# A change to a kernel

A Trainium2 kernel in Tile. Each change is traced through the code before it is run; then its result is given, and at the end why.

## The inputs

From the reference program:

~~~python
kernel_name = 'mk_conv_attn_hybrid_d4_conv_nchw256_a631f3'
~~~

The reference program's inputs, by name, type and shape:

~~~text
x: float32 [2, 256, 32, 32]
L0_conv_Wq: float32 [256, 256]
L0_conv_bq: float32 [256]
L0_conv_Wk: float32 [256, 256]
L0_conv_bk: float32 [256]
L0_conv_Wv: float32 [256, 256]
L0_conv_bv: float32 [256]
L0_conv_Wo: float32 [256, 256]
L0_conv_bo: float32 [256]
L1_conv_gn_w: float32 [256]
L1_conv_gn_b: float32 [256]
L1_conv_w_in: float32 [1536, 256]
L1_conv_w_out: float32 [256, 512]
L1_conv_b_out: float32 [256]
L2_attn_w_qkv: float32 [768, 256]
L2_attn_b_qkv: float32 [768]
L2_attn_rel_pos: float32 [8, 127]
L2_attn_w_out: float32 [256, 256]
L2_attn_b_out: float32 [256]
L2_ffn_Wr: float32 [256, 8]
L2_ffn_br: float32 [8]
L2_ffn_ln_g: float32 [8, 256]
L2_ffn_ln_b: float32 [8, 256]
L2_ffn_W1: float32 [8, 256, 1024]
L2_ffn_b1: float32 [8, 1024]
L2_ffn_W2: float32 [8, 1024, 256]
L2_ffn_b2: float32 [8, 256]
L3_attn_Wt: float32 [256, 32]
L3_attn_Wx: float32 [256, 32]
L3_attn_bh: float32 [32]
L3_attn_Wa: float32 [32, 1]
L3_attn_ba: float32 [1]
L3_ffn_gate_w: float32 [256, 8]
L3_ffn_gate_b: float32 [8]
L3_ffn_W1: float32 [8, 256, 512]
L3_ffn_b1: float32 [8, 512]
L3_ffn_W2: float32 [8, 512, 256]
L3_ffn_b2: float32 [8, 256]
~~~

## The kernel

This version passes the check below. Parts that the changes do not touch are left out, as marked.

~~~python
from contextlib import ExitStack
import numpy as np
import concourse.bacc as bacc
import concourse.bass as bass
import concourse.tile as tile
from concourse import mybir
from concourse._compat import with_exitstack
from concourse.bass_utils import run_bass_kernel_spmd
from concourse.masks import make_identity
F32 = mybir.dt.float32
BF16 = mybir.dt.bfloat16
I32 = mybir.dt.int32
# ... lines 13 to 15 left out
AX = mybir.AxisListType
PSUM = bass.MemoryType.PSUM
P = 128
B, C, N = 2, 256, 1024
T = B * N
NT = T // P
CC = C // P
CH = 512
NCH = T // CH
WIN = 64
SHIFT = WIN // 2
E = 8
MASKED = -1.0e30
SAFE = 50.0
# ... lines 30 to 32 left out
def broadcast(ap, shape):
    return ap.unsqueeze(len(shape) - 1).to_broadcast(shape)
class Stack:
    def __init__(self, ctx, tc, ins, out):
        self.tc, self.nc, self.ins, self.out = tc, tc.nc, ins, out
        nc = self.nc
        self.const = ctx.enter_context(tc.tile_pool(name="const", bufs=1))
        self.small = ctx.enter_context(tc.tile_pool(name="small", bufs=4))
        self.ident = self.const.tile([P, P], F32, name="ident")
        make_identity(nc, self.ident)
        self.ones = self.const.tile([P, P], F32, name="ones")
        nc.gpsimd.memset(self.ones, 1.0)
        self.halves = self.const.tile([P, P], BF16, name="halves")
        nc.gpsimd.memset(self.halves, 0.0)
# ... lines 47 to 52 stand in the diff
        if view is not None:
            src = src.rearrange(view, **kw)
        t = pool.tile(list(shape or src.shape), F32, name=f"sb_{name}")
        (engine or self.nc.sync).dma_start(out=t, in_=src)
        return t
    def load_row(self, pool, name):
        src = self.ins[name]
        t = pool.tile([P, src.shape[0]], F32, name=f"sb_{name}")
        self.nc.scalar.dma_start(out=t, in_=src.partition_broadcast(P))
        return t
    def rsqrt(self, var, eps):
        nc = self.nc
        n = var.shape[1]
        t = self.small.tile([P, n], F32, name="rs_t", tag=f"rs_t{n}")
        nc.vector.tensor_scalar(t, var, eps, None, ALU.add)
        nc.scalar.activation(t, t, AF.Sqrt)
        r = self.small.tile([P, n], F32, name="rs_r", tag=f"rs_r{n}")
        nc.vector.reciprocal(r, t)
        return r
    def layer_norm(self, dst, src, eps):
        nc = self.nc
        st = self.small.tile([P, NT, 6], F32, name="ln_st", bufs=2)
        mv = self.small.tile([P, NT, 2], F32, name="ln_mv", bufs=2)
# ... lines 76 to 79 left out
        for i in range(NT):
            nc.vector.tensor_scalar(
                dst[:, i, :], src[:, i, :], mv[:, i, 0:1], rs[:, i : i + 1], ALU.subtract, ALU.mult
            )
    def to_channels(self, dst, src, psum):
        nc = self.nc
        for g in range(NT // 4):
            for c in range(CC):
                ps = psum.tile([P, 4, P], F32, name="tr")
                for k in range(4):
                    nc.tensor.transpose(ps[:, k, :], src[:, 4 * g + k, c * P : (c + 1) * P], self.ident)
                to = dst[:, c, g * 4 * P : (g + 1) * 4 * P].rearrange("p (k t) -> p k t", k=4)
                if c % 2:
                    nc.scalar.copy(to, ps)
                else:
                    nc.vector.tensor_copy(to, ps)
    def attention(self, chunks, pools, group):
        nc = self.nc
        p_t, p_o, p_r, sb = pools
        steps = [(c, j) for c in chunks for j in range(c["n"])]
        weights = {}
        def score(n):
# ... lines 102 to 107 left out
            nc.scalar.activation(e, ps, AF.Exp)
# ... lines 109 to 117 left out
        def accumulate(n):
# ... lines 119 to 121 left out
            e = weights.pop(n)
# ... lines 123 to 131 left out
        def divide(c):
            ps = p_r.tile([P, CH], F32, name="ps_row")
            for r in range(2):
                nc.tensor.matmul(
                    ps[64 * r : 64 * r + 64, :], lhsT=self.ones[:, 0:64], rhs=c["sum"][:, r, :],
# ... lines 137 to 139 left out
            nc.vector.reciprocal(den, ps)
            nc.vector.tensor_tensor(c["o"](), c["po"], den, ALU.mult)
        todo = {}
        later = lambda at, *fs: todo.setdefault(at, []).extend(fs)
        at = 0
# ... lines 145 to 154 left out
        for g in range(-1, at + 2):
# ... lines 156 to 161 left out
            for f in todo.pop(g, []):
                f()
    def attention_pools(self, ctx, group):
        pool = lambda name, bufs: ctx.enter_context(self.tc.tile_pool(name=name, bufs=bufs, space=PSUM))
        sb = ctx.enter_context(self.tc.tile_pool(name="att_sb", bufs=2))
        n = (3, 1, 1) if group > 2 else (2, 2, 2)
        return *(pool(name, k) for name, k in zip(("p_t", "p_o", "p_r"), n)), sb
    def squares(self, sb, p_r, src, to):
        nc = self.nc
        n = src.shape[1]
        sq = sb.tile([P, n], BF16, name="sq", tag=f"sq{n}", bufs=2)
        nc.gpsimd.tensor_tensor(sq, src, src, ALU.mult)
        for j in range(n // CH):
            ps = p_r.tile([P, CH], F32, name="ps_row")
            nc.tensor.matmul(ps, lhsT=self.halves, rhs=sq[:, j * CH : (j + 1) * CH], start=True, stop=True)
            nc.vector.tensor_reduce(to[:, j : j + 1], ps, AX.X, ALU.max)
    def bound(self, p_r, qs, ks, at):
        nc = self.nc
        m = self.small.tile([P, 2], F32, name="bd_m")
        nc.vector.tensor_reduce(m[:, 0:1], qs, AX.X, ALU.max)
        nc.vector.tensor_reduce(m[:, 1:2], ks, AX.X, ALU.max)
        ps = p_r.tile([1, 2, P], F32, name="ps_bd", tag="ps_row")
        for r in range(2):
            nc.tensor.transpose(ps[:, r, :], m[:, r : r + 1], self.ident)
        one = self.small.tile([1, 2], F32, name="bd_one")
        nc.vector.tensor_reduce(one, ps, AX.X, ALU.max)
# ... lines 188 to 198 stand in the diff
            w = ctx.enter_context(tc.tile_pool(name="l0_w", bufs=1))
            big = ctx.enter_context(tc.tile_pool(name="l0_big", bufs=1))
            wq, wv = (self.load(w, n, "(c p) o -> p c o", p=P) for n in ("wq", "wv"))
            wk = w.tile([P, CC, 4, 2, 64], F32, name="sb_wk2")
            for c in range(CC):
                for r in range(2):
                    nc.scalar.dma_start(
                        out=wk[:, c, :, r, :],
                        in_=self.ins["wk"][c * P : (c + 1) * P].rearrange("p (h d) -> p h d", d=64),
                    )
            wo = self.load(w, "wo", "(c p) o -> p c o", p=P)
            bq, bk, bo = (self.load(w, n) for n in ("bq", "bk2", "bo"))
            bv = self.load_row(w, "bv")
# ... lines 212 to 214 left out
            with tc.tile_pool(name="l0_xn", bufs=1) as xp, tc.tile_pool(
                name="l0_ps", bufs=4, space=PSUM
            ) as psum:
                xn = self.group_norm0(xp, psum, xT)
                def project(to, weight, bias, scale, t):
                    ps = psum.tile([P, CH], F32, name="ps_qk", tag="ps_row")
                    for c in range(CC):
                        nc.tensor.matmul(
                            ps, lhsT=weight(c), rhs=xn[:, c, t * CH : (t + 1) * CH],
                            start=(c == 0), stop=(c == CC - 1),
                        )
                    nc.vector.tensor_scalar(to[:, t * CH : (t + 1) * CH], ps, bias, scale, ALU.add, ALU.mult)
                for t in range(NCH):
                    for h in range(4):
                        project(
# ... lines 230 to 232 left out
                    for o in range(CC):
                        project(
                            q[:, o, :], lambda c: wq[:, c, o * P : (o + 1) * P], bq[:, o : o + 1], 0.125, t
                        )
                    for i in range(t * CH // P, (t + 1) * CH // P):
                        ps = psum.tile([P, C], F32, name="ps_v", tag="ps_row")
# ... lines 239 to 250 left out
            qs = big.tile([P, CC * NCH], F32, name="qs")
            ks = big.tile([P, 4 * NCH], F32, name="ks")
# ... lines 253 to 262 left out
            def chunk(t, o):
                def prepare():
                    if o == 0:
                        outs[t] = sb.tile([P, CC, CH], F32, name="oT")
# ... lines 267 to 277 left out
            chunks = [chunk(t, o) for t in range(NCH) for o in range(CC)]
            chunks[0]["extras"] = [
                *(lambda o=o: self.squares(sb, p_r, q[:, o, :], qs[:, o * NCH : (o + 1) * NCH]) for o in range(CC)),
                *(lambda h=h: self.squares(sb, p_r, k[:, h, :], ks[:, h * NCH : (h + 1) * NCH]) for h in range(4)),
# ... lines 282 to 284 left out
    def group_norm0(self, xp, psum, xT):
# ... lines 286 to 305 left out
        mean, var = self.pool_stats(xp, psum, mv, lambda ps, r: nc.tensor.matmul(
# ... lines 307 to 339 left out
    def group_norm1(self, w, psum, xT):
        nc = self.nc
        whole = w.tile([P, P], F32, name="whole")
        nc.gpsimd.memset(whole, 1.0 / C)
# ... lines 344 to 351 left out
        def average(ps, rows):
            for o in range(CC):
                for c in range(CC):
                    nc.tensor.matmul(
                        ps[:, o * B : (o + 1) * B], lhsT=whole, rhs=rows[:, c * B : (c + 1) * B],
                        start=(c == 0), stop=(c == CC - 1),
                    )
        mean, var = self.pool_stats(w, psum, mv, average)
        return mean, self.rsqrt(var, 1e-5)
    def layer1(self, xT, w_in, w_out, gn_w, gn_b, b_out):
        tc, nc = self.tc, self.nc
        HEADS, HID = 8, 512
        PAIRS = HEADS // 2
        with ExitStack() as ctx:
            w = ctx.enter_context(tc.tile_pool(name="l1_w", bufs=1))
            big = ctx.enter_context(tc.tile_pool(name="l1_big", bufs=1))
            qk = ctx.enter_context(tc.tile_pool(name="l1_qk", bufs=3))
# ... lines 369 to 371 left out
            xn, v, oT, q, k = {}, {}, {}, {}, {}
            qs = w.tile([P, B * PAIRS * 2], F32, name="qs")
            ks = w.tile([P, B * PAIRS * 2], F32, name="ks")
            def image(b):
                xn[b] = big.tile([P, CC, N], F32, name="xn", bufs=2)
                for c in range(CC):
                    j = c * B + b
                    nc.vector.tensor_scalar(
                        xn[b][:, c, :], xT[:, c, b * N : (b + 1) * N],
                        mean[:, j : j + 1], rs[:, j : j + 1], ALU.subtract, ALU.mult,
                    )
                    nc.vector.tensor_scalar(
                        xn[b][:, c, :], xn[b][:, c, :], gn_w[:, c : c + 1], gn_b[:, c : c + 1],
                        ALU.mult, ALU.add,
                    )
                v[b] = big.tile([P, N // P, HID], F32, name="v", bufs=2)
                oT[b] = big.tile([P, PAIRS, N], F32, name="oT")
                for i in range(N // P):
# ... lines 390 to 395 left out
                    nc.scalar.copy(v[b][:, i, :], ps)
            def heads(b, pair):
                for part, to, scale, sums in ((0, q, 0.125, qs), (1, k, 1.0, ks)):
                    to[b, pair] = qk.tile([P, N], F32, name="qh" if part == 0 else "kh")
                    for t in range(N // CH):
# ... lines 401 to 407 left out
                        nc.scalar.activation(to[b, pair][:, t * CH : (t + 1) * CH], ps, AF.Copy, scale=scale)
# ... lines 409 to 412 left out
            def output(b):
                for t in range(N // CH):
                    for o in range(CC):
                        ps = p_r.tile([P, CH], F32, name="ps_row")
                        for c in range(PAIRS):
                            nc.tensor.matmul(
                                ps, lhsT=w_out[:, c, o * P : (o + 1) * P],
                                rhs=oT[b][:, c, t * CH : (t + 1) * CH],
# ... lines 421 to 423 left out
                        nc.vector.scalar_tensor_tensor(x, ps, b_out[:, o : o + 1], x, ALU.add, ALU.add)
            def chunk(b, pair, t):
# ... lines 426 to 435 left out
                cols = slice(t * CH, (t + 1) * CH)
                return {
                    "prepare": prepare,
                    "n": N // P,
                    "q": lambda: q[b, pair][:, cols],
                    "k": lambda j: [
                        k[b, pair][64 * r : 64 * r + 64, j * P : (j + 1) * P] for r in range(2)
                    ],
                    "v": lambda j: [v[b][:, j, (2 * pair + r) * 64 : (2 * pair + r + 1) * 64] for r in range(2)],
                    "o": lambda: oT[b][:, pair, cols],
                    "finish": finish,
                    "extras": [lambda: measure(b, pair)] if t == 0 else [],
                }
            self.attention(
                [chunk(b, p, t) for b in range(B) for p in range(PAIRS) for t in range(N // CH)], pools, 2
            )
# ... lines 452 to 462 stand in the diff
            b_v, b_out = self.load_row(w, "b_v"), self.load_row(w, "wa_b_out")
            rel = self.ins["rel_pos"]
            turned = w.tile([P, H, WIN], F32, name="turned")
            bias = w.tile([P, H, WIN], F32, name="bias")
            last = w.tile([P, H, WIN], F32, name="last")
            for r in range(2):
                nc.sync.dma_start(
                    out=turned[WIN * r : WIN * (r + 1)],
                    in_=bass.AP(rel.tensor, rel.offset, [[1, WIN], [2 * WIN - 1, H], [1, WIN]]),
                )
            nc.vector.tensor_copy(bias, turned[:, :, ::-1])
# ... lines 474 to 558 stand in the diff
                nc.gpsimd.tensor_tensor(t[:, i, :], t[:, i, :], y, ALU.add)
            scores(0)
            for i in range(NT):
# ... lines 562 to 567 stand in the diff
        ctx = ExitStack()
        tmp = ctx.enter_context(self.tc.tile_pool(name="dp_tmp", bufs=1))
        iota = lambda t, pattern, base, by: nc.gpsimd.iota(
            t, pattern=pattern, base=base, channel_multiplier=by, allow_small_or_imprecise_dtypes=True
        )
        self.iota_lo = tl("lo", [P, P])
        iota(self.iota_lo, [[1, P]], 0, 0)
        self.iota_hi = tl("hi", [P, HALVES])
        iota(self.iota_hi, [[1, HALVES]], 0, 0)
        self.iota_block = tl("block", [1, BLOCKS])
        iota(self.iota_block, [[1, BLOCKS]], 0, 0)
        self.partition = tl("partition", [P, 1])
        iota(self.partition, [[0, 1]], 0, 1)
        self.spare = tl("spare", [P, HALVES])
        iota(self.spare, [[P, HALVES]], P + 2 * T, 1)
        self.number = tl("number", [P, 2, NT])
        iota(self.number, [[NT, 2], [1, NT]], 1, 0)
        before = tmp.tile([P, P], F32, name="dp_before")
# ... lines 586 to 589 left out
        self.before = tl("before_bf", [P, P], BF16)
        nc.vector.tensor_copy(self.before, before)
        d = tmp.tile([P, P + E], I32, name="dp_d")
        iota(d, [[1, P + E]], 0, -1)
        low = tmp.tile([P, P + E], I32, name="dp_low")
        nc.vector.tensor_scalar(low, d, E - 1, None, ALU.bitwise_and)
        same = tmp.tile([P, P + E], F32, name="dp_same")
# ... lines 597 to 599 left out
        self.earlier = tl("earlier", [P, P + E], BF16)
        nc.vector.tensor_tensor(self.earlier, same, later, ALU.mult)
        self.ones_bf = tl("ones", [P, P], BF16)
        nc.vector.memset(self.ones_bf, 1.0)
        self.one_e = tl("one_e", [P, E])
        nc.vector.memset(self.one_e, 1.0)
        ctx.close()
    def route(self, pool, psum, uT, wr, br, normalise):
        nc = self.nc
        shape = [P, NT, E]
        tl = lambda name, s=shape: pool.tile(s, F32, name=name)
        ps = psum.tile(shape, F32, name="ps_router", tag="tr")
        for i in range(NT):
            for c in range(CC):
                nc.tensor.matmul(
                    ps[:, i, :], lhsT=uT[:, c, i * P : (i + 1) * P], rhs=wr[:, c, :],
                    start=(c == 0), stop=(c == CC - 1),
                )
        rank = tl("rank", [P, E])
# ... lines 619 to 621 left out
        over_tokens = lambda a: a.unsqueeze(1).to_broadcast(shape)
        one = tl("rt_one", [P, NT])
        lg, p, eq, h0, h1 = (tl(f"rt_{n}") for n in ("lg", "p", "eq", "h0", "h1"))
        top = tl("rt_top", [P, 2, NT])
        nc.vector.tensor_tensor(lg, ps, over_tokens(br), ALU.add)
        nc.vector.tensor_reduce(one, lg, AX.X, ALU.max)
        nc.vector.tensor_tensor(lg, lg, broadcast(one, shape), ALU.subtract)
        nc.scalar.activation(lg, lg, AF.Exp)
        nc.vector.tensor_reduce(one, lg, AX.X, ALU.add)
        nc.vector.reciprocal(one, one)
        nc.vector.tensor_tensor(p, lg, broadcast(one, shape), ALU.mult)
        left = p
        for k, hot in enumerate((h0, h1)):
            nc.vector.tensor_reduce(top[:, k, :], left, AX.X, ALU.max)
            nc.vector.tensor_tensor(eq, left, broadcast(top[:, k, :], shape), ALU.is_equal)
            nc.vector.tensor_tensor(eq, eq, over_tokens(rank), ALU.mult)
            nc.vector.tensor_reduce(one, eq, AX.X, ALU.max)
            nc.vector.tensor_tensor(hot, over_tokens(rank), broadcast(one, shape), ALU.is_equal)
            if hot is h0:
                nc.vector.scalar_tensor_tensor(lg, hot, -2.0, p, ALU.mult, ALU.add)
                left = lg
        if normalise:
            nc.vector.tensor_tensor(one, top[:, 0, :], top[:, 1, :], ALU.add)
            nc.vector.reciprocal(one, one)
            nc.vector.tensor_tensor(top, top, one.unsqueeze(1).to_broadcast([P, 2, NT]), ALU.mult)
        return (h0, h1), top
    def dispatch(self, pool, psum, hots):
        nc = self.nc
        tl = lambda name, shape, dtype=F32: pool.tile(shape, dtype, name=f"dp_{name}")
        W = NT * E
        flat = lambda a: a.rearrange("p i e -> p (i e)")
        chosen = tl("chosen", [P, W], BF16)
        nc.vector.tensor_tensor(chosen, flat(hots[0]), flat(hots[1]), ALU.add)
        ps = psum.tile([P, 1], F32, name="ps_count", tag="tr")
        nc.tensor.matmul(ps, lhsT=chosen, rhs=self.ones_bf[:, 0:1], start=True, stop=True)
        count = tl("count", [P, P], BF16)
        nc.vector.tensor_scalar(count, self.ones_bf, ps, None, ALU.mult)
        ps = psum.tile([P, W + E], F32, name="ps_place", tag="tr")
# ... lines 660 to 662 left out
        blocks = tl("blocks", [P, E], I32)
        nc.vector.tensor_scalar(blocks, ps[:, W:], float(BLOCK - 1), None, ALU.add)
        nc.vector.tensor_scalar(blocks, blocks, BLOCK.bit_length() - 1, None, ALU.arith_shift_right)
        number, end, base = (tl(n, [P, E]) for n in ("number", "end", "base"))
        nc.vector.tensor_copy(number, blocks)
        nc.vector.tensor_tensor_scan(end, self.one_e, number, 0.0, ALU.mult, ALU.add)
        nc.vector.tensor_tensor(base, end, number, ALU.subtract)
        nc.vector.tensor_scalar(base, base, float(BLOCK), 1.0, ALU.mult, ALU.add)
        shape = [P, NT, E]
        place = tl("place", shape)
        nc.vector.tensor_tensor(
            place, ps[:, 0:W].rearrange("p (i e) -> p i e", e=E), base.unsqueeze(1).to_broadcast(shape), ALU.add
        )
        slot = tl("slot", [P, 2, NT])
# ... lines 677 to 706 left out
        spare, row = tl("spare", [P, HALVES]), tl("row", [P, HALVES])
# ... lines 708 to 722 left out
    def experts(self, t, rows, slots, top, w1, w2, hid, scaled, finish=lambda g: None):
# ... lines 724 to 728 left out
        with ExitStack() as ctx:
            wp = ctx.enter_context(tc.tile_pool(name="ex_w", bufs=2))
            sb = ctx.enter_context(tc.tile_pool(name="ex_sb", bufs=2))
# ... lines 732 to 814 left out
    def additive_attention(self, t, u, uT):
        tc, nc = self.tc, self.nc
        U, R = 32, 4
        with ExitStack() as ctx:
            w = ctx.enter_context(tc.tile_pool(name="aa_w", bufs=1))
            sb = ctx.enter_context(tc.tile_pool(name="aa_sb", bufs=2))
# ... lines 821 to 832 left out
            J, M = 4, U // R
# ... lines 834 to 836 left out
            for r in range(R):
                rows = slice(r * U, (r + 1) * U)
# ... lines 839 to 843 left out
            with tc.tile_pool(name="aa_ps", bufs=2, space=PSUM) as psum:
                for g in range(NCH):
                    for n in ("wt", "wx"):
# ... lines 847 to 857 left out
                        for r in range(R):
                            rows = slice(r * U, (r + 1) * U)
# ... lines 860 to 864 left out
            p_t = ctx.enter_context(tc.tile_pool(name="aa_t", bufs=1, space=PSUM))
            p_v = ctx.enter_context(tc.tile_pool(name="aa_v", bufs=2, space=PSUM))
            def scores(i, between):
                keys = kT[:, (i // (N // P)) * N : (i // (N // P) + 1) * N]
                pe = p_e.tile([P, 2, CH], F32, name="ps_e")
                for m in range(M):
                    for j in range(J):
                        h = sb.tile([P, 2, CH], F32, name="th", bufs=6)
                        nc.scalar.activation(
                            h, keys.rearrange("p (a b) -> p a b", a=2), AF.Tanh,
                            bias=qb[:, i, j * M + m : j * M + m + 1],
                        )
                        for a in range(2):
                            nc.tensor.matmul(
                                pe[U * j : U * (j + 1), a, :], lhsT=pick[:, m, :], rhs=h[:, a, :],
                                start=(m == 0), stop=(m == M - 1),
                            )
                    if m == 0:
                        between()
                return pe
            def softmax(pe):
                m, nb, s, rec = (self.small.tile([P, 1], F32, name=f"aa_{n}") for n in ("m", "nb", "s", "rec"))
# ... lines 887 to 893 left out
            def values(i, p, rec):
                b = i // (N // P)
                pt = p_t.tile([P, N // P, P], F32, name="ps_pt")
                for j in range(N // P):
                    nc.tensor.transpose(pt[:, j, :], p[:, j * P : (j + 1) * P], self.ident)
                ptT = sb.tile([P, N // P, P], F32, name="ptT")
                nc.vector.tensor_copy(ptT, pt)
                av = p_v.tile([P, C], F32, name="ps_v")
                for j in range(N // P):
                    nc.tensor.matmul(
                        av, lhsT=ptT[:, j, :], rhs=u[:, b * (N // P) + j, :],
                        start=(j == 0), stop=(j == N // P - 1),
                    )
                nc.vector.scalar_tensor_tensor(t[:, i, :], av, rec, t[:, i, :], ALU.mult, ALU.add)
# ... lines 908 to 914 left out
    def run(self):
        tc, nc, ins = self.tc, self.nc, self.ins
        with ExitStack() as ctx:
            with tc.tile_pool(name="xT", bufs=1, side="right") as xp:
# ... lines 919 to 929 left out
                with tc.tile_pool(name="tok_ps", bufs=4, space=PSUM) as psum:
                    for i in range(NT):
                        ps = psum.tile([P, CC, P], F32, name="tr")
                        for c in range(CC):
                            nc.tensor.transpose(ps[:, c, :], xT[:, c, i * P : (i + 1) * P], self.ident)
                        to = t[:, i, :].rearrange("p (c d) -> p c d", c=CC)
# ... lines 936 to 939 left out
            tok2 = ctx.enter_context(tc.tile_pool(name="tok2", bufs=1))
            u = tok2.tile([P, NT, C], F32, name="u")
            uT = tok2.tile([P, CC, T], F32, name="uT")
            def norm(src=t, dst=u, dstT=uT):
                self.layer_norm(dst, src, 1e-5)
                with tc.tile_pool(name="norm_ps", bufs=3, space=PSUM) as psum:
# ... lines 946 to 948 left out
            def store(src):
                rows = tc.dram_tile([T, C], F32, name="rows")
# ... lines 951 to 958 left out
            with ExitStack() as l2:
# ... lines 960 to 962 left out
                with tc.tile_pool(name="rt_ps", bufs=1, space=PSUM) as psum:
                    hots, top = self.route(w, psum, uT, wr, br, True)
                    self.layer_norm(u, u, 1e-5)
                    rows = store(u)
# ... lines 967 to 971 left out
            with ExitStack() as l3:
# ... lines 973 to 975 left out
                rows = store(u)
                with tc.tile_pool(name="rt_ps", bufs=1, space=PSUM) as psum:
# ... lines 978 to 981 left out
                def finish(g):
                    b, at = g * CH // N, g * CH % N
                    for c in range(CC):
# ... lines 985 to 991 left out
                        to = self.out[b, c * P : (c + 1) * P, :]
# ... lines 993 to 997 left out
class General(Stack):
    def attention(self, chunks, pools):
        nc = self.nc
        p_s, p_t, p_o, p_r, sb = pools
# ... lines 1002 to 1057 left out
    def attention_pools(self, ctx):
        pool = lambda name, bufs: ctx.enter_context(self.tc.tile_pool(name=name, bufs=bufs, space=PSUM))
        sb = ctx.enter_context(self.tc.tile_pool(name="att_sb", bufs=2))
        return pool("p_s", 3), pool("p_t", 2), pool("p_o", 2), pool("p_r", 1), sb
    def layer0(self, xT):
        tc, nc = self.tc, self.nc
        with ExitStack() as ctx:
            w = ctx.enter_context(tc.tile_pool(name="l0_w", bufs=1))
            big = ctx.enter_context(tc.tile_pool(name="l0_big", bufs=1))
# ... lines 1067 to 1075 left out
            with tc.tile_pool(name="l0_xn", bufs=1) as xp, tc.tile_pool(
# ... lines 1077 to 1149 left out
            def chunk(t, h):
                def prepare():
                    if h == 0:
                        outs[t] = sb.tile([P, CC, CH], F32, name="oT")
# ... lines 1154 to 1162 left out
            self.attention([chunk(t, h) for t in range(NCH) for h in range(4)], pools)
    def layer1(self, xT, w_in, w_out, gn_w, gn_b, b_out):
        tc, nc = self.tc, self.nc
        HEADS, HID = 8, 512
        with ExitStack() as ctx:
            w = ctx.enter_context(tc.tile_pool(name="l1_w", bufs=1))
            big = ctx.enter_context(tc.tile_pool(name="l1_big", bufs=1))
            qk = ctx.enter_context(tc.tile_pool(name="l1_qk", bufs=3))
            whole = w.tile([P, P], F32, name="whole")
            nc.gpsimd.memset(whole, 1.0 / C)
# ... lines 1173 to 1182 left out
            def average(ps, rows):
                for o in range(CC):
                    for c in range(CC):
                        nc.tensor.matmul(
                            ps[:, o * B : (o + 1) * B], lhsT=whole, rhs=rows[:, c * B : (c + 1) * B],
# ... lines 1188 to 1191 left out
            xn, v, oT, q, k = {}, {}, {}, {}, {}
            def image(b):
                xn[b] = big.tile([P, CC, N], F32, name="xn", bufs=2)
                for c in range(CC):
                    j = c * B + b
                    nc.vector.tensor_scalar(
                        xn[b][:, c, :], xT[:, c, b * N : (b + 1) * N],
                        mean[:, j : j + 1], rs[:, j : j + 1], ALU.subtract, ALU.mult,
                    )
                    nc.vector.tensor_scalar(
                        xn[b][:, c, :], xn[b][:, c, :], gn_w[:, c : c + 1], gn_b[:, c : c + 1],
                        ALU.mult, ALU.add,
                    )
                v[b] = big.tile([P, N // P, HEADS, 128], F32, name="v", bufs=2)
                oT[b] = big.tile([P, HID // P, N], F32, name="oT")
                nc.gpsimd.memset(v[b][:, :, :, 64:128], 1.0)
                for i in range(N // P):
# ... lines 1209 to 1214 left out
                    nc.scalar.copy(v[b][:, i, :, 0:64], ps.rearrange("p (h d) -> p h d", d=64))
            def heads(b, pair):
                for part, to, scale in ((0, q, 0.125), (1, k, 1.0)):
                    for r in range(2):
                        to[b, 2 * pair + r] = qk.tile([65, N], F32, name="qh" if part == 0 else "kh")
                    for t in range(N // CH):
# ... lines 1221 to 1227 left out
                        for r in range(2):
                            nc.scalar.activation(
                                to[b, 2 * pair + r][0:64, t * CH : (t + 1) * CH],
# ... lines 1231 to 1234 left out
            def output(b):
                for t in range(N // CH):
                    for o in range(CC):
                        ps = p_r.tile([P, CH], F32, name="ps_row")
                        for c in range(HID // P):
                            nc.tensor.matmul(
                                ps, lhsT=w_out[:, c, o * P : (o + 1) * P],
                                rhs=oT[b][:, c, t * CH : (t + 1) * CH],
# ... lines 1243 to 1245 left out
                        nc.vector.scalar_tensor_tensor(x, ps, b_out[:, o : o + 1], x, ALU.add, ALU.add)
            def chunk(b, h, t):
# ... lines 1248 to 1251 left out
                        heads(b, h // 2)
                cols = slice(t * CH, (t + 1) * CH)
                return {
                    "prepare": prepare,
                    "q": lambda: q[b, h][:, cols],
                    "k": lambda: k[b, h],
                    "v": lambda i: v[b][:, i, h, :],
                    "o": lambda: oT[b][64 * (h % 2) : 64 * (h % 2) + 64, h // 2, cols],
                    "finish": lambda: output(b) if h == HEADS - 1 and t == N // CH - 1 else None,
                }
# ... lines 1262 to 1267 stand in the diff
    stack.run()
    with tc.If(stack.verdict() == 0):
        with ExitStack() as again:
            General(again, tc, ins, out).run()
def _columns(a):
    return np.asarray(a).reshape(-1, P).T
def _by_partition(a):
    return a.reshape(E, -1, P, a.shape[2]).transpose(0, 2, 1, 3).reshape(E, P, -1)
def _first(w1, *vectors):
    return np.concatenate([_by_partition(w1), *(_by_partition(v[:, :, None]) for v in vectors)], axis=2)
def _second(w2, b2):
    return np.concatenate([_by_partition(w2), np.repeat(b2[:, None, :], P, axis=1)], axis=2)
def _laid_out(i):
    a = {k: np.asarray(v) for k, v in i.items()}
    return {
        "x": a["x"].reshape(B, C, N),
# ... lines 1284 to 1288 left out
        "bk": _columns(a["L0_conv_bk"]),
        "bk2": np.tile(a["L0_conv_bk"].reshape(4, 1, 64), (1, 2, 1)).reshape(4, P).T,
        "bv": a["L0_conv_bv"],
        "bo": _columns(a["L0_conv_bo"]),
        "gn_w": _columns(a["L1_conv_gn_w"]),
        "gn_b": _columns(a["L1_conv_gn_b"]),
        "l1_w_in": a["L1_conv_w_in"].T,
        "l1_w_out": a["L1_conv_w_out"].T,
        "l1_b_out": _columns(a["L1_conv_b_out"]),
# ... lines 1298 to 1304 stand in the diff
        "br": a["L2_ffn_br"],
        "l2_w1": _first(a["L2_ffn_W1"], a["L2_ffn_b1"], a["L2_ffn_ln_g"], a["L2_ffn_ln_b"]),
        "l2_w2": _second(a["L2_ffn_W2"], a["L2_ffn_b2"]),
        "wt": a["L3_attn_Wt"],
        "wx": a["L3_attn_Wx"],
        "bh": a["L3_attn_bh"].reshape(-1, 1),
        "wa": a["L3_attn_Wa"],
        "ba": a["L3_attn_ba"],
        "gate_w": a["L3_ffn_gate_w"],
# ... lines 1314 to 1317 left out
def kernel(**inputs):
    nc = bacc.Bacc("TRN2", target_bir_lowering=False, num_devices=1)
    arrays, ins = {}, {}
    for name, a in _laid_out(inputs).items():
        a = np.ascontiguousarray(a)
        arrays[f"in_{name}"] = a
        ins[name] = nc.dram_tensor(
            f"in_{name}", a.shape, mybir.dt.from_np(a.dtype), kind="ExternalInput"
        ).ap()
    out = nc.dram_tensor("out", (B, C, N), F32, kind="ExternalOutput").ap()
    with tile.TileContext(nc) as tc:
        stack_kernel(tc, ins, out)
    r = run_bass_kernel_spmd(nc, [arrays], core_ids=[0])
    return r.results[0]["out"].reshape(B, C, 32, 32)
~~~

## The check

Each version is built for the chip and then run in the instruction-level simulator with its race detector on. The run must end, and the outputs must be finite and agree with the reference within bounds. A version can fail by a data race, a semaphore race, a deadlock, NaN or inf, wrong values, a read of memory that it has not written, or a refusal by the build. The simulator fills memory that was never written with NaN and refuses most reads of bytes that still belong to an earlier tile. Tile gives a tile its slot at its first write; tiles of one tag take their slots in the order in which the code first writes them, while other ready work may be reordered; a deadlock over slots is found when the kernel is built.

## Change 1, to the kernel above

~~~diff
--- before.py
+++ after.py
@@ -47,6 +47,7 @@
         for r in range(2):
             nc.gpsimd.memset(self.halves[64 * r : 64 * r + 64, 64 * r : 64 * r + 64], 1.0)
         self.bounds = self.const.tile([1, 2], F32, name="bounds")
+        self.extremes = self.const.tile([P, 2], F32, name="extremes")
         self.tables()
     def load(self, pool, name, view=None, shape=None, engine=None, **kw):
         src = self.ins[name]
@@ -188,11 +189,22 @@
         nc.vector.tensor_tensor(self.bounds[:, at : at + 1], one[:, 0:1], one[:, 1:2], ALU.mult)
     def verdict(self):
         nc = self.nc
-        ok = self.small.tile([1, 2], F32, name="vd_ok")
-        nc.vector.tensor_scalar(ok, self.bounds, SAFE * SAFE, None, ALU.is_le)
-        both = self.const.tile([1, 1], I32, name="vd_both")
-        nc.vector.tensor_tensor(both, ok[:, 0:1], ok[:, 1:2], ALU.mult)
-        return nc.values_load(both, min_val=0, max_val=1)
+        tl = lambda name, shape: self.small.tile(shape, F32, name=f"vd_{name}")
+        with self.tc.tile_pool(name="vd_ps", bufs=1, space=PSUM) as psum:
+            ps = psum.tile([1, 2, P], F32, name="ps_vd")
+            for r in range(2):
+                nc.tensor.transpose(ps[:, r, :], self.extremes[:, r : r + 1], self.ident)
+            most = tl("most", [1, 2])
+            nc.vector.tensor_reduce(most, ps, AX.X, ALU.max)
+        ok = tl("ok", [1, 4])
+        nc.vector.tensor_scalar(ok[:, 0:2], self.bounds, SAFE * SAFE, None, ALU.is_le)
+        nc.vector.tensor_scalar(ok[:, 2:3], most[:, 0:1], 2.0**40, None, ALU.is_le)
+        nc.vector.tensor_scalar(ok[:, 3:4], most[:, 1:2], -(2.0**-60), None, ALU.is_le)
+        both = tl("both", [1, 2])
+        nc.vector.tensor_tensor(both, ok[:, 0:2], ok[:, 2:4], ALU.mult)
+        verdict = self.const.tile([1, 1], I32, name="vd_verdict")
+        nc.vector.tensor_tensor(verdict, both[:, 0:1], both[:, 1:2], ALU.mult)
+        return nc.values_load(verdict, min_val=0, max_val=1)
     def layer0(self, xT):
         tc, nc = self.tc, self.nc
         with ExitStack() as ctx:
@@ -452,11 +464,12 @@
     def window_attention(self, t, u, uT):
         tc, nc = self.tc, self.nc
         H, D = 8, 32
+        Q = P // D
         with ExitStack() as ctx:
             w = ctx.enter_context(tc.tile_pool(name="wa_w", bufs=1))
             sb = ctx.enter_context(tc.tile_pool(name="wa_sb", bufs=2))
             psum = lambda name, bufs: ctx.enter_context(tc.tile_pool(name=name, bufs=bufs, space=PSUM))
-            p_mm, p_s, p_pt, p_av = psum("wa_mm", 2), psum("wa_s", 2), psum("wa_pt", 1), psum("wa_av", 2)
+            p_mm, p_s, p_av = psum("wa_mm", 2), psum("wa_s", 2), psum("wa_av", 2)
             w_qkv = self.load(w, "w_qkv", "(c p) o -> p c o", p=P)
             w_out = self.load(w, "wa_w_out", "(c p) o -> p c o", p=P)
             b_qk = self.load(w, "b_qk")
@@ -474,85 +487,81 @@
             nc.vector.tensor_copy(last, bias)
             nc.vector.memset(last[WIN : WIN + SHIFT, :, SHIFT:WIN], MASKED)
             nc.vector.memset(last[WIN + SHIFT : P, :, 0:SHIFT], MASKED)
-            probs = [w.tile([P, H, P], F32, name=f"probs{i}") for i in range(2)]
-            for p in probs:
-                nc.gpsimd.memset(p, 0.0)
-            q, k, v = {}, {}, {}
+            inverse = w.tile([P, NT, 2, 2, WIN], F32, name="inverse")
+            q, k, v, e = {}, {}, {}, {}
             def project(g):
-                q[g] = sb.tile([D, H, CH], F32, name="qh")
-                k[g] = sb.tile([D, H, CH], F32, name="kh")
-                for o in range(2 * CC):
-                    ps = p_mm.tile([P, CH], F32, name="ps_mm")
-                    for c in range(CC):
-                        nc.tensor.matmul(
-                            ps, lhsT=w_qkv[:, c, o * P : (o + 1) * P], rhs=uT[:, c, g * CH : (g + 1) * CH],
-                            start=(c == 0), stop=(c == CC - 1),
-                        )
-                    for r in range(4):
-                        to = (q if o < CC else k)[g][:, (o % CC) * 4 + r, :]
-                        rows = slice(D * r, D * (r + 1))
-                        if r % 2:
-                            nc.scalar.activation(to, ps[rows, :], AF.Identity, bias=b_qk[rows, o : o + 1])
+                for to, first, name in ((q, 0, "qh"), (k, CC, "kh")):
+                    to[g] = sb.tile([P, CC, CH], F32, name=name)
+                    for o in range(CC):
+                        ps = p_mm.tile([P, CH], F32, name="ps_mm")
+                        at = (first + o) * P
+                        for c in range(CC):
+                            nc.tensor.matmul(
+                                ps, lhsT=w_qkv[:, c, at : at + P], rhs=uT[:, c, g * CH : (g + 1) * CH],
+                                start=(c == 0), stop=(c == CC - 1),
+                            )
+                        bias_of = b_qk[:, first + o : first + o + 1]
+                        if o % 2:
+                            nc.scalar.activation(to[g][:, o, :], ps, AF.Identity, bias=bias_of)
                         else:
-                            nc.vector.tensor_scalar(to, ps[rows, :], b_qk[rows, o : o + 1], None, ALU.add)
+                            nc.vector.tensor_scalar(to[g][:, o, :], ps, bias_of, None, ALU.add)
             def scores(i):
                 g, at = i // 4, (i % 4) * P
                 if at == 0:
                     project(g)
-                v[i] = sb.tile([P, H, D + 1], F32, name="va", bufs=4)
-                nc.gpsimd.memset(v[i][:, :, D : D + 1], 1.0)
+                v[i] = sb.tile([P, C], F32, name="va", bufs=4)
                 ps = p_mm.tile([P, C], F32, name="ps_mm")
                 for c in range(CC):
                     nc.tensor.matmul(
                         ps, lhsT=uT[:, c, i * P : (i + 1) * P], rhs=w_qkv[:, c, 2 * C :],
                         start=(c == 0), stop=(c == CC - 1),
                     )
-                nc.vector.tensor_tensor(
-                    v[i][:, :, 0:D], ps.rearrange("p (h d) -> p h d", d=D),
-                    b_v.rearrange("p (h d) -> p h d", d=D), ALU.add,
-                )
+                nc.vector.tensor_tensor(v[i], ps, b_v, ALU.add)
                 s = p_s.tile([P, H, WIN], F32, name="ps_s")
-                for h in range(H):
-                    for r in range(2):
-                        cols = slice(at + WIN * r, at + WIN * (r + 1))
-                        nc.tensor.matmul(
-                            s[WIN * r : WIN * (r + 1), h, :], lhsT=q[g][:, h, cols], rhs=k[g][:, h, cols],
-                            start=True, stop=True,
-                        )
-                l = sb.tile([P, H, WIN], F32, name="l")
+                for o in range(CC):
+                    for a in range(Q):
+                        rows = slice(D * a, D * (a + 1))
+                        for r in range(2):
+                            cols = slice(at + WIN * r, at + WIN * (r + 1))
+                            nc.tensor.matmul(
+                                s[WIN * r : WIN * (r + 1), o * Q + a, :], lhsT=k[g][rows, o, cols],
+                                rhs=q[g][rows, o, cols], start=True, stop=True,
+                            )
+                l = sb.tile([P, H, WIN], F32, name="l", bufs=3)
                 nc.vector.scalar_tensor_tensor(
                     l, s, float(D) ** -0.5, last if (i + 1) % (N // P) == 0 else bias, ALU.mult, ALU.add
                 )
-                m = self.small.tile([P, H], F32, name="wa_m")
-                nc.vector.tensor_reduce(m, l, AX.X, ALU.max)
-                nc.vector.tensor_tensor(l, l, broadcast(m, [P, H, WIN]), ALU.subtract)
-                for r in range(2):
-                    rows = slice(WIN * r, WIN * (r + 1))
-                    nc.scalar.activation(probs[i % 2][rows, :, rows], l[rows], AF.Exp)
+                nc.scalar.activation(l, l, AF.Exp)
+                e[i] = l
             def values(i):
-                pt = p_pt.tile([P, H, P], F32, name="ps_pt")
-                for h in range(H):
-                    nc.tensor.transpose(pt[:, h, :], probs[i % 2][:, h, :], self.ident)
-                ptT = sb.tile([P, H, P], F32, name="ptT")
-                nc.scalar.copy(ptT[:, 0 : H // 2], pt[:, 0 : H // 2])
-                nc.vector.tensor_copy(ptT[:, H // 2 :], pt[:, H // 2 :])
-                av = p_av.tile([P, H, D + 1], F32, name="ps_av")
-                for h in range(H):
-                    nc.tensor.matmul(av[:, h, :], lhsT=ptT[:, h, :], rhs=v[i][:, h, :], start=True, stop=True)
-                rec = self.small.tile([P, H], F32, name="wa_rec")
-                nc.vector.reciprocal(rec, av[:, :, D])
-                o = sb.tile([P, H, D], F32, name="o")
-                nc.vector.tensor_tensor(o, av[:, :, 0:D], broadcast(rec, [P, H, D]), ALU.mult)
-                o = o.rearrange("p h d -> p (h d)")
-                tr = p_mm.tile([P, CC, P], F32, name="ps_mm")
-                for c in range(CC):
-                    nc.tensor.transpose(tr[:, c, :], o[:, c * P : (c + 1) * P], self.ident)
-                oT = sb.tile([P, CC, P], F32, name="oT")
-                nc.scalar.copy(oT, tr)
+                av = p_av.tile([P, 2, 4, P], F32, name="ps_av")
+                l, va = e.pop(i), v.pop(i)
+                for o in range(CC):
+                    for a in range(Q):
+                        h = o * Q + a
+                        for r in range(2):
+                            rows = slice(WIN * r, WIN * (r + 1))
+                            nc.tensor.matmul(
+                                av[D * a : D * (a + 1), r, 0, WIN * o : WIN * (o + 1)],
+                                lhsT=va[rows, D * h : D * (h + 1)], rhs=l[rows, h, :], start=True, stop=True,
+                            )
+                for a in range(Q):
+                    for r in range(2):
+                        rows = slice(WIN * r, WIN * (r + 1))
+                        nc.tensor.matmul(
+                            av[D * a : D * (a + 1), r, 1, :], lhsT=self.ones[rows, 0:D],
+                            rhs=l[rows, a : a + Q + 1 : Q, :], start=True, stop=True,
+                        )
+                rec = inverse[:, i]
+                turn = lambda x: x.rearrange("p r (o q) -> p o r q", o=CC)
+                nc.vector.reciprocal(rec, turn(av[:, :, 1, :]))
+                oT = sb.tile([P, CC, 2, WIN], F32, name="oT")
+                nc.vector.tensor_tensor(oT, turn(av[:, :, 0, :]), rec, ALU.mult)
                 ps = p_mm.tile([P, C], F32, name="ps_mm")
                 for c in range(CC):
                     nc.tensor.matmul(
-                        ps, lhsT=oT[:, c, :], rhs=w_out[:, c, :], start=(c == 0), stop=(c == CC - 1)
+                        ps, lhsT=oT[:, c].rearrange("p r q -> p (r q)"), rhs=w_out[:, c, :],
+                        start=(c == 0), stop=(c == CC - 1),
                     )
                 y = sb.tile([P, C], F32, name="y")
                 nc.vector.tensor_tensor(y, ps, b_out, ALU.add)
@@ -562,6 +571,9 @@
                 if i + 1 < NT:
                     scores(i + 1)
                 values(i)
+            every = inverse.rearrange("p i o r q -> p (i o r q)")
+            nc.vector.tensor_reduce(self.extremes[:, 0:1], every, AX.X, ALU.max)
+            nc.vector.tensor_reduce(self.extremes[:, 1:2], every, AX.X, ALU.min, negate=True)
     def tables(self):
         nc = self.nc
         tl = lambda name, shape, dtype=F32: self.const.tile(shape, dtype, name=f"dp_{name}")
@@ -1262,6 +1274,119 @@
             self.attention(
                 [chunk(b, h, t) for b in range(B) for h in range(HEADS) for t in range(N // CH)], pools
             )
+    def window_attention(self, t, u, uT):
+        tc, nc = self.tc, self.nc
+        H, D = 8, 32
+        with ExitStack() as ctx:
+            w = ctx.enter_context(tc.tile_pool(name="wa_w", bufs=1))
+            sb = ctx.enter_context(tc.tile_pool(name="wa_sb", bufs=2))
+            psum = lambda name, bufs: ctx.enter_context(tc.tile_pool(name=name, bufs=bufs, space=PSUM))
+            p_mm, p_s, p_pt, p_av = psum("wa_mm", 2), psum("wa_s", 2), psum("wa_pt", 1), psum("wa_av", 2)
+            w_qkv = self.load(w, "w_qkv", "(c p) o -> p c o", p=P)
+            w_out = self.load(w, "wa_w_out", "(c p) o -> p c o", p=P)
+            b_qk = self.load(w, "b_qk")
+            b_v, b_out = self.load_row(w, "b_v"), self.load_row(w, "wa_b_out")
+            rel = self.ins["rel_pos_forth"]
+            turned = w.tile([P, H, WIN], F32, name="turned")
+            bias = w.tile([P, H, WIN], F32, name="bias")
+            last = w.tile([P, H, WIN], F32, name="last")
+            for r in range(2):
+                nc.sync.dma_start(
+                    out=turned[WIN * r : WIN * (r + 1)],
+                    in_=bass.AP(rel.tensor, rel.offset, [[1, WIN], [2 * WIN - 1, H], [1, WIN]]),
+                )
+            nc.vector.tensor_copy(bias, turned[:, :, ::-1])
+            nc.vector.tensor_copy(last, bias)
+            nc.vector.memset(last[WIN : WIN + SHIFT, :, SHIFT:WIN], MASKED)
+            nc.vector.memset(last[WIN + SHIFT : P, :, 0:SHIFT], MASKED)
+            probs = [w.tile([P, H, P], F32, name=f"probs{i}") for i in range(2)]
+            for p in probs:
+                nc.gpsimd.memset(p, 0.0)
+            q, k, v = {}, {}, {}
+            def project(g):
+                q[g] = sb.tile([D, H, CH], F32, name="qh")
+                k[g] = sb.tile([D, H, CH], F32, name="kh")
+                for o in range(2 * CC):
+                    ps = p_mm.tile([P, CH], F32, name="ps_mm")
+                    for c in range(CC):
+                        nc.tensor.matmul(
+                            ps, lhsT=w_qkv[:, c, o * P : (o + 1) * P], rhs=uT[:, c, g * CH : (g + 1) * CH],
+                            start=(c == 0), stop=(c == CC - 1),
+                        )
+                    for r in range(4):
+                        to = (q if o < CC else k)[g][:, (o % CC) * 4 + r, :]
+                        rows = slice(D * r, D * (r + 1))
+                        if r % 2:
+                            nc.scalar.activation(to, ps[rows, :], AF.Identity, bias=b_qk[rows, o : o + 1])
+                        else:
+                            nc.vector.tensor_scalar(to, ps[rows, :], b_qk[rows, o : o + 1], None, ALU.add)
+            def scores(i):
+                g, at = i // 4, (i % 4) * P
+                if at == 0:
+                    project(g)
+                v[i] = sb.tile([P, H, D + 1], F32, name="va", bufs=4)
+                nc.gpsimd.memset(v[i][:, :, D : D + 1], 1.0)
+                ps = p_mm.tile([P, C], F32, name="ps_mm")
+                for c in range(CC):
+                    nc.tensor.matmul(
+                        ps, lhsT=uT[:, c, i * P : (i + 1) * P], rhs=w_qkv[:, c, 2 * C :],
+                        start=(c == 0), stop=(c == CC - 1),
+                    )
+                nc.vector.tensor_tensor(
+                    v[i][:, :, 0:D], ps.rearrange("p (h d) -> p h d", d=D),
+                    b_v.rearrange("p (h d) -> p h d", d=D), ALU.add,
+                )
+                s = p_s.tile([P, H, WIN], F32, name="ps_s")
+                for h in range(H):
+                    for r in range(2):
+                        cols = slice(at + WIN * r, at + WIN * (r + 1))
+                        nc.tensor.matmul(
+                            s[WIN * r : WIN * (r + 1), h, :], lhsT=q[g][:, h, cols], rhs=k[g][:, h, cols],
+                            start=True, stop=True,
+                        )
+                l = sb.tile([P, H, WIN], F32, name="l")
+                nc.vector.scalar_tensor_tensor(
+                    l, s, float(D) ** -0.5, last if (i + 1) % (N // P) == 0 else bias, ALU.mult, ALU.add
+                )
+                m = self.small.tile([P, H], F32, name="wa_m")
+                nc.vector.tensor_reduce(m, l, AX.X, ALU.max)
+                nc.vector.tensor_tensor(l, l, broadcast(m, [P, H, WIN]), ALU.subtract)
+                for r in range(2):
+                    rows = slice(WIN * r, WIN * (r + 1))
+                    nc.scalar.activation(probs[i % 2][rows, :, rows], l[rows], AF.Exp)
+            def values(i):
+                pt = p_pt.tile([P, H, P], F32, name="ps_pt")
+                for h in range(H):
+                    nc.tensor.transpose(pt[:, h, :], probs[i % 2][:, h, :], self.ident)
+                ptT = sb.tile([P, H, P], F32, name="ptT")
+                nc.scalar.copy(ptT[:, 0 : H // 2], pt[:, 0 : H // 2])
+                nc.vector.tensor_copy(ptT[:, H // 2 :], pt[:, H // 2 :])
+                av = p_av.tile([P, H, D + 1], F32, name="ps_av")
+                for h in range(H):
+                    nc.tensor.matmul(av[:, h, :], lhsT=ptT[:, h, :], rhs=v[i][:, h, :], start=True, stop=True)
+                rec = self.small.tile([P, H], F32, name="wa_rec")
+                nc.vector.reciprocal(rec, av[:, :, D])
+                o = sb.tile([P, H, D], F32, name="o")
+                nc.vector.tensor_tensor(o, av[:, :, 0:D], broadcast(rec, [P, H, D]), ALU.mult)
+                o = o.rearrange("p h d -> p (h d)")
+                tr = p_mm.tile([P, CC, P], F32, name="ps_mm")
+                for c in range(CC):
+                    nc.tensor.transpose(tr[:, c, :], o[:, c * P : (c + 1) * P], self.ident)
+                oT = sb.tile([P, CC, P], F32, name="oT")
+                nc.scalar.copy(oT, tr)
+                ps = p_mm.tile([P, C], F32, name="ps_mm")
+                for c in range(CC):
+                    nc.tensor.matmul(
+                        ps, lhsT=oT[:, c, :], rhs=w_out[:, c, :], start=(c == 0), stop=(c == CC - 1)
+                    )
+                y = sb.tile([P, C], F32, name="y")
+                nc.vector.tensor_tensor(y, ps, b_out, ALU.add)
+                nc.gpsimd.tensor_tensor(t[:, i, :], t[:, i, :], y, ALU.add)
+            scores(0)
+            for i in range(NT):
+                if i + 1 < NT:
+                    scores(i + 1)
+                values(i)
 @with_exitstack
 def stack_kernel(ctx: ExitStack, tc: tile.TileContext, ins, out):
     stack = Stack(ctx, tc, ins, out)
@@ -1298,7 +1423,8 @@
         "w_qkv": a["L2_attn_w_qkv"].T,
         "b_qk": _columns(a["L2_attn_b_qkv"][: 2 * C]),
         "b_v": a["L2_attn_b_qkv"][2 * C :],
-        "rel_pos": a["L2_attn_rel_pos"],
+        "rel_pos": a["L2_attn_rel_pos"][:, ::-1],
+        "rel_pos_forth": a["L2_attn_rel_pos"],
         "wa_w_out": a["L2_attn_w_out"].T,
         "wa_b_out": a["L2_attn_b_out"],
         "wr": a["L2_ffn_Wr"],
~~~

### Trace

1. The diff, hunk by hunk.
- Hunk 1 adds the constant tile `extremes` [128, 2].
- Hunk 2 makes `verdict` transpose `extremes` into `ps_vd` [1, 2, 128] and multiply four flags.
- Hunk 3 adds `Q = P // D` = 4 and drops the pool `wa_pt`.
- Hunk 4 keeps `q` and `k` as [128, 2, 512] with four heads per 128 partitions, computes scores with keys on partitions, drops the max subtraction and `probs`, makes `av` [128, 2, 4, 128], and writes `inverse`.
- Hunk 5 reduces `inverse` into `extremes`.
- Hunk 6 gives `General` the old `window_attention`, reading `rel_pos_forth`.
- Hunk 7 reverses `rel_pos` on the host and adds `rel_pos_forth`.

2. PSUM space. `ps_mm` is 512 fp32, one bank, times 2. `ps_s` is 8 × 64 × 4 = 2048 bytes, one bank, times 2. `ps_av` is 2 × 4 × 128 × 4 = 4096 bytes, two banks, times 2. The total is 2 + 2 + 4 = 8 banks. The old pools took 2 + 2 + 2 (`ps_pt`, 4096 bytes) + 2 (264 fp32, one bank each) = 8, so the count has not grown. `ps_vd` is 1024 bytes and opens after `stack.run()` has closed its pools. Space fits.

3. `project`. For `q`, `first` = 0 gives `at` = 0 and 128. For `k`, `first` = 2 gives 256 and 384. Bias columns are 0, 1 and 2, 3 of `b_qk`, which has 512 / 128 = 4 columns. Head h = o·4 + a lies at partitions 32a to 32a + 31 of chunk o, the same mapping as the old `(o % CC) * 4 + r`. Each `ps` is read whole by a single engine. The projection is unchanged in value.

4. The score matmuls. The lines are `s[WIN * r : WIN * (r + 1), o * Q + a, :], lhsT=k[g][rows, o, cols]` and `rhs=q[g][rows, o, cols]`, with `rows = slice(D * a, D * (a + 1))`. Running i = 0, o = 0:
- a = 0, r = 0: operands at partitions 0–31, output partitions 0–63, columns 0–63.
- a = 0, r = 1: operands at partitions 0–31, output partitions 64–127, columns 0–63.
- a = 1, r = 0: operands at partitions 32–63, output partitions 0–63, columns 64–127.
- a = 2: operands at 64–95, columns 128–191.
- a = 3: operands at 96–127, columns 192–255.
- o = 1 repeats the four starts over columns 256–511; the last matmul, a = 3, r = 1, writes partitions 64–127, columns 448–511.

The Trainium skill, "TensorE: Matmul & The Clock Gate", states that the row tile follows from where `lhsT` and `rhs` start in SBUF, at 0, 32, 64 or 96, so the starts are legal. It also states that small-K matmuls in distinct row groups run concurrently, a few nanoseconds apart. All sixteen matmuls write the tile `s`, which is exactly one bank.

5. Do two row tiles meet in one bank and quadrant? The matmul a = 0, r = 0 (row tile 0) and the matmul a = 1, r = 0 (row tile 32) both write quadrants 0 and 1 of the bank of `s`. Only the matmul a = 0, r = 1 stands between them on the queue, and it writes the other two quadrants. The Trainium skill, "PSUM — Partial Sum Buffer", states that different column tiles may share a bank on disjoint partitions, but different row tiles may not access one bank at the same time, and that software has to synchronise them; disjoint columns do not help. Tile gives two TensorE instructions queue order only, which does not cover writes from different row tiles. Matmuls start and end in program order, yet their streams overlap, so order alone does not separate them. No printed line puts a wait between them: the o = 0 chunks of `q[0]` and `k[0]`, which both read, are complete before the first score, and no other engine touches `s` until the `scalar_tensor_tensor`. The old code held `q` and `k` as [32, 8, 512] at partition 0, so every score matmul used row tile 0. The change introduces an unordered pair of PSUM writes in `scores(0)`, and again in every trip to i = 15.

6. The `av` matmuls. The index `r` steps 4 × 128 fp32 = 2048 bytes, so r = 0 is the first bank and r = 1 the second. Operands start at partition 64r, with K = 64. Row tile 0 therefore writes only the first bank and row tile 64 only the second. Within a bank, `a` picks output partitions 32a to 32a + 31, which are column tiles. Slot 0 takes columns 64·o to 64·o + 63; slot 1 takes columns 128–255. Every matmul has `start=True, stop=True`; a start clears bits and leaves data, and nothing accumulates. Here the layout keeps the row tiles apart, which `s` does not.

7. Values. `s` now holds [key, head, query]. `rhs=l[rows, a : a + Q + 1 : Q, :]` picks heads a and a + 4, 128 columns, so slot 1 holds the sums over keys as (o q) on the 32 partitions of head a. `turn` gives [p, o, r, q] for both slots. Slots 2 and 3 are never written and never read. `oT[:, c]` has channel 128c + 32a + d on partitions and token (r q) on columns, matching `w_out[:, c, :]`. Each vector instruction has one PSUM input.

8. Bias. `turned[p, h, j]` = rel[h, p + j] and `bias[p, h, j]` = rel[h, p + 63 − j]. The old form has p = query, j = key: index query − key + 63. With the reversed table the index is 126 − (p + 63 − j) = 63 − p + j, and with p = key, j = query this is query − key + 63 again. The two `MASKED` blocks are mirror images, so the mask survives the transpose. Exp of −1e30 gives 0, and each query keeps at least 32 unmasked keys.

9. Slots. `l` now lives until `values(i)`; `scores(i + 1)` writes the next one first, so two are live against `bufs=3`. `va` has two live against 4. `project(g + 1)` at i + 1 = 4, 8, 12 takes the second `qh` and `kh` slot. No cycle forms. The in-place Exp and its readers are ordered by Tile.

10. `extremes` and the verdict. All sixteen `inverse[:, i]` are written before the two reductions, which fill both columns before `verdict` reads them. The flags demand every reciprocal between 2^-60 and 2^40. The Trainium skill does not say whether `negate=True` is accepted by `tensor_reduce`. If `General` runs, it uses the old code with the unreversed table.

11. Weighing. Space, layout, bias, slots and first writes close in steps 2, 3 and 6 to 10. Overflow of the unshifted Exp depends on data and is only possible. The pair in step 5 arises on every schedule, at the first window tile, before any such value is used. The forecast is failure by a PSUM bank conflict: score matmuls from row tiles 0, 32, 64 and 96 write the single bank of `ps_s` with nothing but queue order between them.

Verdict before the run: it fails with a data race (chance of passing: 6 in 100).

### Result

The version failed with a data race.

~~~text
PsumBankConflict: PSUM bank conflict (core 0): PE WRITE(ps_s_6571) and the earlier PE WRITE(ps_s_6571) both use PSUM bank 2, partitions 0-31, and nothing orders them: the earlier instruction is PE instruction #3033 and engine PE is only synchronized with PE instructions through #3028. PSUM collision: two Tensor Engine matmuls from different row tiles (stationary operands at SBUF partitions 0 and 32, tiling mode 32x64) write the same PSUM bank quadrant (partitions 0-63 and 0-63) without ordering. The PE array runs different row tiles of one tiling mode concurrently; on trn2 this is NRT error 1004 (PSUM_COLLISION) at 4 or more fp32 columns per matmul and silently wrong sums at 1-2 columns.
Prior Instruction I-6572 :  PE Matmult out=[dt.float32@ps_s_6571_set:[[512, 64], [1, 64]]] in=[dt.float32@qh_6548_set:[[1024, 32], [1, 64]], dt.float32@kh_6557_set:[[1024, 32], [1, 64]]] start_tensor_calc=True stop_tensor_calc=True tile_size=(32, 64) tile_position=(0, 0) 
Current Instruction I-6574 :  PE Matmult out=[dt.float32@ps_s_6571_set+64:[[512, 64], [1, 64]]] in=[dt.float32@qh_6548_set+32768:[[1024, 32], [1, 64]], dt.float32@kh_6557_set+32768:[[1024, 32], [1, 64]]] start_tensor_calc=True stop_tensor_calc=True tile_size=(32, 64) tile_position=(32, 0) 
~~~

## Trying a fix

Step 5 found it: `ps_s_6571` is PSUM bank 2; I-6572 is a = 0, r = 0 at tile position (0, 0), and I-6574 is a = 1, r = 0 at (32, 0). Each of the four row tiles needs its own bank.

~~~diff
--- before.py
+++ after.py
@@ -470,5 +470,5 @@
             sb = ctx.enter_context(tc.tile_pool(name="wa_sb", bufs=2))
             psum = lambda name, bufs: ctx.enter_context(tc.tile_pool(name=name, bufs=bufs, space=PSUM))
-            p_mm, p_s, p_av = psum("wa_mm", 2), psum("wa_s", 2), psum("wa_av", 2)
+            p_mm, p_s, p_av = psum("wa_mm", 2), psum("wa_s", 1), psum("wa_av", 1)
             w_qkv = self.load(w, "w_qkv", "(c p) o -> p c o", p=P)
             w_out = self.load(w, "wa_w_out", "(c p) o -> p c o", p=P)
@@ -518,5 +518,5 @@
                     )
                 nc.vector.tensor_tensor(v[i], ps, b_v, ALU.add)
-                s = p_s.tile([P, H, WIN], F32, name="ps_s")
+                s = p_s.tile([P, Q, CH // WIN, WIN], F32, name="ps_s")
                 for o in range(CC):
                     for a in range(Q):
@@ -525,11 +525,14 @@
                             cols = slice(at + WIN * r, at + WIN * (r + 1))
                             nc.tensor.matmul(
-                                s[WIN * r : WIN * (r + 1), o * Q + a, :], lhsT=k[g][rows, o, cols],
+                                s[WIN * r : WIN * (r + 1), a, o, :], lhsT=k[g][rows, o, cols],
                                 rhs=q[g][rows, o, cols], start=True, stop=True,
                             )
                 l = sb.tile([P, H, WIN], F32, name="l", bufs=3)
-                nc.vector.scalar_tensor_tensor(
-                    l, s, float(D) ** -0.5, last if (i + 1) % (N // P) == 0 else bias, ALU.mult, ALU.add
-                )
+                table = last if (i + 1) % (N // P) == 0 else bias
+                for o in range(CC):
+                    heads = slice(o * Q, (o + 1) * Q)
+                    nc.vector.scalar_tensor_tensor(
+                        l[:, heads, :], s[:, :, o, :], float(D) ** -0.5, table[:, heads, :], ALU.mult, ALU.add
+                    )
                 nc.scalar.activation(l, l, AF.Exp)
                 e[i] = l
~~~

Index `a` now steps 8 × 64 fp32, one 2 KiB bank, so every bank of `s` sees one row tile. The banks total 2 + 4 + 2 = 8. With one slot each, `ps_s` and `ps_av` wait only for vector reads already issued, so no cycle forms. Only written columns of `s` are read. Numerical faults the race hid, or a refusal of the four-bank read, remain possible but less likely. Chance of passing: 86 in 100.

The patched version passed the check.

The run confirms the patched version in the simulator; it was not run on a chip. The patch cures the fault: each row tile writes its own bank. "Each of the four row tiles needs its own bank" is too strong, since a wait between row tiles would also serve. It gives up the second buffer of `ps_s` and `ps_av`, and two vector instructions replace one. No other printed place needs mending.

## Why change 1 failed

The rule is the one in the message: different row tiles must not write one bank and quadrant at once, even on disjoint columns. Before the change, `q` and `k` lay on 32 partitions from 0, so all score matmuls used one row tile. On trn2 the message gives error 1004 at 4 or more fp32 columns per matmul; these write 64, so the fault is real on a chip.

The trace in hindsight. Step 5 decided it and named the reported pair. Step 2's totals of 8 banks, old and new, recount correctly, and so does step 6's "slot 1 takes columns 128–255". Step 7's "Each vector instruction has one PSUM input" holds for the vector instructions of `values`. The doubt of step 10 is settled as far as the build: the version with `negate=True` built and reached the simulator. The possible Exp overflow of step 11 did not fail the patched version, which also omits the max subtraction. The result does not print which branch `verdict` chose, so the pass alone does not show that the bounds held and `General` stayed unused.

To carry over. When a change moves small-K matmul operands to different start partitions (0, 32, 64, 96), work out the PSUM bank and quadrant of each output: matmuls from different row tiles of one tiling mode must not write the same bank and quadrant without a wait or an explicit drain between them, since disjoint columns and queue order do not separate them. A bank for each row tile is one way to keep them apart.
